# A change to a kernel

A Trainium2 kernel in raw Bass. Each change is traced through the code before it is run; then its result is given, and at the end why.

## The inputs

From the reference program:

~~~python
kernel_name = 'mk_vit_tower_d1_tok_img768_r4_3629e8'
~~~

The reference program's inputs, by name, type and shape:

~~~text
x: float32 [8, 3, 128, 128]
L0_tok_W: float32 [192, 768]
L0_tok_b: float32 [192]
L0_attn_Wq: float32 [192, 192]
L0_attn_bq: float32 [192]
L0_attn_Wk: float32 [192, 192]
L0_attn_bk: float32 [192]
L0_attn_Wv: float32 [192, 192]
L0_attn_bv: float32 [192]
L0_attn_Wo: float32 [192, 192]
L0_attn_bo: float32 [192]
L0_ffn_gate_w: float32 [32, 192]
L0_ffn_W1: float32 [32, 192, 512]
L0_ffn_b1: float32 [32, 512]
L0_ffn_W2: float32 [32, 512, 512]
L0_ffn_b2: float32 [32, 512]
L0_ffn_W3: float32 [32, 512, 64]
L0_ffn_b3: float32 [32, 64]
L0_ffn_Wl: float32 [32, 64, 192]
L0_ffn_bl: float32 [32, 192]
~~~

## The kernel

This version passes the check below. Parts that the changes do not touch are left out, as marked.

~~~python
from contextlib import ExitStack
import concourse.bass as bass
from concourse import mybir
F32 = mybir.dt.float32
BF16 = mybir.dt.bfloat16
I32 = mybir.dt.int32
U32 = mybir.dt.uint32
ALU = mybir.AluOpType
ACT = mybir.ActivationFunctionType
AX = mybir.AxisListType
P = 128
TOKENS, D = 512, 192
TILES = TOKENS // P
SEQ = 64
FEAT = 768
KT = FEAT // P
HEADS, HD = 12, 16
D0, D1 = 128, 64
H0, H1 = D0 // HD, D1 // HD
HP = HEADS // 2
VC = 2 * (HD + 1)
E, HID, BOT = 32, 512, 64
HT = HID // P
# ... lines 24 to 43 stand in the diff
            return ctx.enter_context(nc.sbuf_tensor(name, shape, dt))
        def sem(name):
            return ctx.enter_context(nc.semaphore(name))
        ring = sb("ring", [P, RING, WC])
        cst = sb("cst", [P, NC_])
        def const(i):
            return cst[:, C_AT[i]:C_AT[i + 1]]
# ... lines 51 to 56 left out
        g0, g1 = sb("g0", [P, E]), sb("g1", [D1, E])
# ... lines 58 to 64 left out
        trib = sb("trib", [P, P], BF16)
        onesb = sb("onesb", [P, P], BF16)
        halfneg = sb("halfneg", [P, 1])
        h = sb("h", [P, TILES, D])
        stats = sb("stats", [P, TILES, 6])
        mv = sb("mv", [P, TILES, 2])
        rstd = sb("rstd", [P, TILES])
# ... lines 72 to 78 left out
        kx0 = sb("kx0", [P, 2, 2, H0 * SEQ])
        kx1 = sb("kx1", [P, 2, 2, H1 * SEQ])
# ... lines 81 to 83 left out
        prob = sb("prob", [P, 2, HEADS * SEQ])
        pT = sb("pT", [P, 2, HP * P])
        rden = sb("rden", [P, 2, HEADS])
# ... lines 87 to 130 stand in the diff
        s_lo = [sem(f"s_lo{i}") for i in range(RING)]
        s_hi = [sem(f"s_hi{i}") for i in range(RING)]
# ... lines 133 to 162 stand in the diff
                sp.dma_start(ring[:, s, 0:LO], experts_d[pair, :, 0:LO]).then_inc(s_lo[s], 16)
            def load_hi(pair, s):
                sp.dma_start(ring[:, s, LO:WC], experts_d[pair, :, LO:WC]).then_inc(s_hi[s], 16)
            def load_rows(unit_, s):
                sp.dma_start(xs[:, s, :], by_unit[:, bass.ds(unit_, 1), :].rearrange("p u c -> p (u c)"))\
                    .then_inc(s_xs[s], 16)
            by_unit = slots_d.rearrange("(u p) c -> p u c", p=P)
            sp.dma_start(xp[:, 0, :], xp_d[0]).then_inc(s_xp[0], 16)
            sp.dma_start(wt[:], wt_d).then_inc(s_wt, 16)
            sp.dma_start(cst[:], consts_d).then_inc(s_cst, 16)
            sp.dma_start(rows[:], rows_d.partition_broadcast(P)).then_inc(s_rows, 16)
            sp.dma_start(xp[:, 1, :], xp_d[1]).then_inc(s_xp[1], 16)
            sp.dma_start(wqk0[:], wqk_d[0:D0]).then_inc(s_wqkv, 16)
            sp.dma_start(wqk1[:], wqk_d[D0:D]).then_inc(s_wqkv, 16)
            sp.dma_start(wv0[:], wv_d[0:D0]).then_inc(s_wqkv, 16)
            sp.dma_start(wv1[:], wv_d[D0:D]).then_inc(s_wqkv, 16)
# ... lines 179 to 181 left out
            for t in range(2, TILES):
                sp.dma_start(xp[:, t, :], xp_d[t]).then_inc(s_xp[t], 16)
            for dst, src in ((wo0[:], wo_d[0:D0]), (wo1[:], wo_d[D0:D]), (g0[:], gate_d[0:D0]),
                             (g1[:], gate_d[D0:D]), (b12[:], b12_d), (b3[:], b3_d), (bl[:], bl_d)):
                sp.dma_start(dst, src).then_inc(s_late, 16)
            for u in range(RING):
# ... lines 188 to 227 stand in the diff
            def done(ins, signal):
                ins.then_inc(signal, 1)
                finished.append(signal)
                pool.wait_ge(signal, finished.count(signal))
            done(pool.memset(vbd[:], 0.0), s_set)
            vr = vbd[:].rearrange("p t i (c v) -> p (t i c) v", v=VC)
            done(pool.memset(vr[0:64, :, HD:HD + 1], 1.0), s_set)
            done(pool.memset(vr[64:P, :, VC - 1:VC], 1.0), s_set)
# ... lines 236 to 247 stand in the diff
                done(pool.tensor_tensor(rstd[:, t:t + 1], rstd[:, t:t + 1], halfneg[:], ALU.pow), ready)
            def ln1(t):
                inverse_root(t, st1, rs1)
            def rope_cos(t):
# ... lines 252 to 258 left out
            def hbo_add(t):
                pool.wait_ge(xn_done, t + 1)
# ... lines 261 to 302 stand in the diff
            act.activation(identb[:], ident, ACT.Copy)
# ... lines 304 to 310 stand in the diff
                act.activation(dst[0:D1, t % 2, 1, :], src_bank[0:D1, P:2 * P], ACT.Copy).then_inc(done, 1)
            def xn_t(t):
# ... lines 313 to 315 left out
            def q_t(t):
                if t >= 2:
                    act.wait_ge(sc_ps, t - 1)
# ... lines 319 to 325 left out
            def exp_s(t):
# ... lines 327 to 329 left out
                act.activation(prob[:, t % 2, :], ssub[:], ACT.Exp).then_inc(exp_done, 1)
            def p_t(t):
                if t >= 2:
                    act.wait_ge(pv_ps, t - 1)
                act.wait_ge(pt_ps, t + 1)
                act.activation(pT[:, t % 2, 0:4 * P], bank[2][:], ACT.Copy)
                act.activation(pT[:, t % 2, 4 * P:6 * P], bank[3][:, 0:2 * P], ACT.Copy).then_inc(pt_done, 1)
            def att_t(t):
# ... lines 338 to 357 stand in the diff
            def copy_2(u):
                act.wait_ge(l2_ps, u + 1)
                act.activation(pre2[:], bank[2][:], ACT.Copy).then_inc(c2_done, 1)
# ... lines 361 to 366 left out
            def unit(u, more):
                copy_2(u)
                if more:
                    copy_1(u + 1)
                gelu_2(u)
                if more:
                    gelu_1(u + 1)
# ... lines 374 to 378 left out
            act.wait_ge(xlist_done, 1)
            extra = act.value_load(xlist[0:1, EXTRA:EXTRA + 1], min_val=0, max_val=EXTRA)
# ... lines 381 to 387 left out
        def _(dve):
            chain = [0]
            def link(ins):
                chain[0] += 1
                ins.then_inc(s_v, 1)
                dve.wait_ge(s_v, chain[0])
            def ln1_a(t):
                dve.wait_ge(embedded, t + 1)
                ins = dve.tensor_tensor(h[:, t, :], bank[t % 2][:, 0:D], rows[:, 0:D], ALU.add)
                ins.then_inc(h_done, 1)
                dve.wait_ge(h_done, t + 1)
                link(dve.bn_stats(stats[:, t, :], h[:, t, :]))
                dve.bn_aggr(mv[:, t, :], stats[:, t, :]).then_inc(st1, 1)
            def ln1_b(t):
                dve.wait_ge(rs1, t + 1)
                if t >= 2:
                    dve.wait_ge(xnt_ps, t - 1)
                dve.wait_ge(st1, t + 1)
                dve.tensor_scalar(xn[:, t % 2, :], h[:, t, :], mv[:, t, 0:1], rstd[:, t:t + 1],
                                  ALU.subtract, ALU.mult).then_inc(xn_done, 1)
            def qkv(t):
# ... lines 409 to 414 left out
                for half in range(2):
                    q = slice(64 * half, 64 * half + 64)
                    c = (HD + 1) * half
                    last = dve.tensor_tensor(
                        vbd[q, t].rearrange("p i (c v) -> p i c v", v=VC)[:, :, :, c:c + HD],
                        bank[5][q, 0:2 * HP * HD].rearrange("p (i c d) -> p i c d", i=2, d=HD),
# ... lines 421 to 426 stand in the diff
                dst = rsin[:].rearrange("p (a n d) -> p a n d", a=2, d=HD)
                sin = const(C_SIN).rearrange("p (a d) -> p a d", a=2).unsqueeze(2)\
# ... lines 429 to 437 left out
                dve.tensor_tensor(rot[:, t % 2, :], rcos[:, t % 2, :], rsin[:], ALU.add).then_inc(rot_done, 1)
            def keys(t):
                dve.wait_ge(kt_ps, t + 1)
                if t >= 2:
                    dve.wait_ge(sc_ps, t - 1)
# ... lines 443 to 447 left out
                last.then_inc(kx0_done, 1)
            def scores(t):
                dve.wait_ge(sc_ps, t + 1)
# ... lines 451 to 459 left out
                dve.tensor_tensor(out[:, H0:HEADS, :], s1, m[:, H0:HEADS].unsqueeze(2).to_broadcast([P, H1, SEQ]),
                                  ALU.subtract).then_inc(sub_done, 1)
            def attend(t):
                dve.wait_ge(pv_ps, t + 1)
                pv = bank[4][:, 0:HP * VC].rearrange("p (n v) -> p n v", v=HD + 1)
                if t >= 2:
                    dve.wait_ge(at_ps, t - 1)
                link(dve.reciprocal(rden[:, t % 2, :], pv[:, :, HD]))
                dve.tensor_tensor(att[:, t % 2, :].rearrange("p (n d) -> p n d", d=HD), pv[:, :, 0:HD],
                                  rden[:, t % 2, :].unsqueeze(2).to_broadcast([P, HEADS, HD]), ALU.mult)\
                    .then_inc(att_done, 1)
            def ln2_a(t):
                dve.wait_ge(wo_ps, t + 1)
                dve.wait_ge(hbo_done, t + 1)
                link(dve.tensor_tensor(h2[:, t, :], bank[0][:, 0:D], h[:, t, :], ALU.add))
                link(dve.bn_stats(stats[:, t, :], h2[:, t, :]))
                dve.bn_aggr(mv[:, t, :], stats[:, t, :]).then_inc(st2, 1)
# ... lines 477 to 535 stand in the diff
            link(dve.tensor_tensor(a, pairs[:, :, 0], pairs[:, :, 1], ALU.max))
            link(dve.tensor_scalar(a, a, 1.0, -1.0, ALU.max, ALU.add))
            src, dst, shift = a, b, 1
            while shift < UNITS:
                dve.tensor_copy(dst[:, 0:shift], src[:, 0:shift])
# ... lines 541 to 546 stand in the diff
            link(dve.tensor_tensor(base, base, const(C_PAIR), ALU.subtract))
            for e in range(2):
# ... lines 549 to 579 stand in the diff
            for t in range(TILES):
                last = dve.tensor_tensor(y0[:, t, :], bank[t // 2 + 2][:, (t % 2) * D:(t % 2 + 1) * D],
                                         h2[:, t, :], ALU.add)
            last.then_inc(y0_done, 1)
# ... lines 584 to 588 left out
            def add_bias(u, pair, k, out, bank_, ready, done):
                dve.wait_ge(ready, u + 1)
                dve.tensor_tensor(out[:].rearrange("p (k s) -> p k s", s=CAP),
                                  bank_[:].rearrange("p (k s) -> p k s", s=CAP),
                                  pair_bias(pair, k).to_broadcast([P, 2 * HT, CAP]), ALU.add).then_inc(done, 1)
            def pair_bias(pair, k):
                return b12[:, bass.ds(pair, 1), k, :].rearrange("p u k -> p (u k)").unsqueeze(2)
            def bottle(u, pair):
                dve.wait_ge(l3_ps, u + 1)
                for half in range(2):
# ... lines 599 to 628 stand in the diff
                with dve.Fori(0, extra) as j:
                    pair = dve.value_load(xlist[0:1, bass.ds(j, 1)], min_val=0, max_val=UNITS - 1)
                    u = j + UNITS
                    rows_in(u, 0)
# ... lines 633 to 640 stand in the diff
            def channels_t(src, out_bank):
                tr(out_bank[:, 0:P], src[:, 0:D0], ident)
                return tr(out_bank[0:D1, P:2 * P], src[:, D0:D], ident)
            def embed(t):
# ... lines 645 to 651 left out
            def xn_t(t):
# ... lines 653 to 655 left out
                channels_t(xn[:, t % 2, :], bank[2]).then_inc(xnt_ps, 1)
            def qkv(t):
                if t >= 1:
                    pe.wait_ge(qkb_done, t)
                    pe.wait_ge(v_done, t)
# ... lines 661 to 671 left out
            def qk_t(t):
# ... lines 673 to 680 left out
            def scores(t):
# ... lines 682 to 701 left out
            def p_t(t):
# ... lines 703 to 708 left out
            def values(t):
                if t == 0:
                    pe.wait_ge(qkb_done, TILES)
                else:
                    pe.wait_ge(att_done, t)
                pe.wait_ge(v_done, t + 1)
# ... lines 715 to 721 left out
                last.then_inc(pv_ps, 1)
            def att_t(t):
                pe.wait_ge(kx1_done, TILES) if t == 0 else pe.wait_ge(at_done, t)
                pe.wait_ge(att_done, t + 1)
                channels_t(att[:, t % 2, :], bank[6]).then_inc(at_ps, 1)
            def project(t):
# ... lines 728 to 730 left out
                else:
                    pe.wait_ge(st2, t)
                pe.wait_ge(at_done, t + 1)
                mm(bank[0][:, 0:D], attT[:, t % 2, 0, :], wo0[:], start=True, stop=False)
                mm(bank[0][:, 0:D], attT[0:D1, t % 2, 1, :], wo1[:], start=False, stop=True).then_inc(wo_ps, 1)
# ... lines 736 to 762 stand in the diff
            for t in range(TILES):
                last = tr(bank[6][0:E, t * P:(t + 1) * P], wd[:, t, :], ident)
            last.then_inc(wdt_ps, 1)
            pe.wait_ge(wdt_done, 1)
# ... lines 767 to 769 left out
            last.then_inc(bl_ps, 1)
            def rows_t(u, s, arrived):
# ... lines 772 to 774 left out
                tr(bank[0][:, P:2 * P], xs[:, s, D1:D], ident).then_inc(x_ps, 1)
            def w1(s, c):
# ... lines 777 to 784 left out
            def hidden_t(u, pre, out_bank, ready, done):
# ... lines 786 to 788 left out
                last.then_inc(done, 1)
# ... lines 790 to 799 left out
            def layer_3(u, s):
                pe.wait_ge(g2_done, u + 1)
                for half in range(2):
                    q = slice(64 * half, 64 * half + 64)
                    for k in range(HT):
                        c = LO + W2C + (half * HT + k) * BOT
                        last = mm(bank[5][q, 0:CAP], ring[:, s, c:c + BOT], h2T[:, k, q], start=k == 0,
                                  stop=k == HT - 1)
# ... lines 808 to 814 stand in the diff
                def arrival(ahead):
                    return (g + (s + ahead) // RING) * 16 + 16
                layer_2(u, s, arrival(0))
                if more:
                    nxt = (s + 1) % RING
                    layer_1(u + 1, nxt, nxt % 2, arrival(1))
                hidden_t(u, pre2, bank[4], c2_done, tb_ps)
                if more:
                    hidden_t(u + 1, pre1, bank[3], c1_done, ta_ps)
                layer_3(u, s)
                if more2:
                    rows_t(u + 2, (s + 2) % RING, arrival(2))
                layer_4(u, s)
            pe.wait_ge(y0_done, 1)
# ... lines 829 to 838 left out
            extra = pe.value_load(xlist[0:1, EXTRA:EXTRA + 1], min_val=0, max_val=EXTRA)
# ... lines 840 to 850 left out
def kernel(**inputs):
# ... lines 852 to 862 left out
    w1 = a["L0_ffn_W1"].reshape(UNITS, 2, D, HID)
    tails = np.concatenate([w1[:, 0, 0:D1], w1[:, 1, D0:D]], 1)
    w2 = a["L0_ffn_W2"].reshape(UNITS, 2, HT, P, HID).transpose(0, 3, 1, 2, 4).reshape(UNITS, P, W2C)
# ... lines 866 to 873 left out
    def put(i, v):
        c[:, C_AT[i]:C_AT[i + 1]] = v
# ... lines 876 to 884 left out
    put(C_COS, np.concatenate([cos2 * scale, cos2], 1))
    put(C_SIN, np.concatenate([sin2 * scale, sin2], 1))
# ... lines 887 to 895 stand in the diff
              "bl": a["L0_ffn_bl"]}
    arrays = {f"in_{k}": np.ascontiguousarray(v) for k, v in arrays.items()}
# ... lines 898 to 903 left out
~~~

## The check

Each version is built for the chip and then run in the instruction-level simulator with its race detector on. The run must end, and the outputs must be finite and agree with the reference within bounds. A version can fail by a data race, a semaphore race, a deadlock, NaN or inf, wrong values, a read of memory that it has not written, or a refusal by the build. The simulator fills memory that was never written with NaN and refuses most reads of bytes that still belong to an earlier tile.

## Change 1, to the kernel above

~~~diff
--- before.py
+++ after.py
@@ -24,20 +24,24 @@
 UNITS = E // 2
 CAP = 64
 EXTRA = 2 * TOKENS // CAP
-ROW = D + 2
+NOWHERE = float(1 << 20)
 RING = 4
 W1C, W2C, W3C = 3 * HID, 2 * HT * HID, 2 * HT * BOT
 LO, HI = W1C, W2C + W3C + D
 WC = LO + HI
 EPS = 1e-5
-C_ID, C_TRI, C_CAUS, C_COS, C_SIN, C_M0, C_M1, C_IOTA, C_OFFA, C_OFFB, C_TOK, C_PAIR = range(12)
-C_COLS = [P, P, SEQ, 2 * HD, 2 * HD, H0, H1, E, 1, 1, TILES + 1, UNITS]
+LAG = 3.0
+(AT_LN1, AT_XNT, AT_QKV, AT_BIAS, AT_ROPE, AT_QKT, AT_SCORES, AT_SOFT, AT_PT, AT_VALUES, AT_ATT,
+ AT_PROJECT, AT_LN2, AT_X2T, AT_GATE, AT_CHOOSE, AT_RANK, AT_SLOT) = (
+    2.5, 5, 6, 8.5, 9.5, 12, 15, 16.5, 19, 21, 23, 26, 28, 30, 32, 33, 35, 36)
+C_ID, C_TRI, C_CAUS, C_COS, C_SIN, C_M0, C_M1, C_IOTA, C_PAIR = range(9)
+C_COLS = [P, P, SEQ, 2 * HD, 2 * HD, H0, H1, E, UNITS]
 C_AT = [sum(C_COLS[:i]) for i in range(len(C_COLS) + 1)]
 NC_ = C_AT[-1]
 def vit_layer(nc, xp_d, wt_d, wqk_d, wv_d, wo_d, gate_d, rows_d, bv_d, consts_d, experts_d,
               b12_d, b3_d, bl_d, out_d):
-    slots_d = nc.dram_tensor("slots_d", ((UNITS + EXTRA) * P, ROW), F32, kind="Internal").ap()
-    sums_d = nc.dram_tensor("sums_d", (TOKENS + P, D), F32, kind="Internal").ap()
+    slots_d = nc.dram_tensor("slots_d", ((UNITS + EXTRA) * P, D), F32, kind="Internal").ap()
+    results_d = nc.dram_tensor("results_d", ((UNITS + EXTRA) * P, D), F32, kind="Internal").ap()
     ctx = ExitStack()
     with ctx:
         def sb(name, shape, dt=F32):
@@ -87,44 +91,45 @@
         att = sb("att", [P, 2, D])
         attT = sb("attT", [P, 2, 2, P])
         h2 = sb("h2", [P, TILES, D])
-        row1 = sb("row1", [P, TILES, ROW])
-        row2 = sb("row2", [P, TILES, ROW])
+        xn2 = sb("xn2", [P, TILES, D])
         xn2T = sb("xn2T", [P, 2, 2, P])
         lg = sb("lg", [P, TILES, E])
-        gs = sb("gs", [P, TILES, E])
-        ge = sb("ge", [P, TILES, E])
-        prb = sb("prb", [P, TILES, E])
         s4 = sb("s4", [P, 8, TILES])
         top = sb("top", [P, TILES, 8])
         topi = sb("topi", [P, TILES, 8], U32)
         topf = sb("topf", [P, TILES, 2])
-        oh1, oh2 = sb("oh1", [P, TILES, E]), sb("oh2", [P, TILES, E])
+        oh = sb("oh", [P, TILES, 2, E])
         ohb = sb("ohb", [P, TILES, E], BF16)
-        ranki = sb("ranki", [P, TILES, E], I32)
-        rtmp = kx0[:].rearrange("p a i n -> p (a i n)")[:, 0:6 * TILES * E].rearrange("p (n c) -> p n c", n=6)
-        sl1, sl2 = sb("sl1", [P, TILES], I32), sb("sl2", [P, TILES], I32)
-        cnt = sb("cnt", [P, E])
+        rtmp = kx0[:].rearrange("p a i n -> p (a i n)")
+        ohr = rtmp[:, 0:TILES * 2 * E].rearrange("p (t k e) -> p t k e", t=TILES, k=2)
+        gs, ge, prb, wd = (rtmp[:, i * P:(i + 1) * P].rearrange("p (t e) -> p t e", e=E) for i in range(2, 6))
+        rank2 = sb("rank2", [P, TILES, 2])
+        slot2 = sb("slot2", [P, 5, TILES, 2])
+        rounds = sb("rounds", [P, TILES, 2], I32)
+        first_sl = sb("first_sl", [P, TILES, 2], I32)
+        spill_sl = sb("spill_sl", [P, TILES, 2], I32)
+        sl = sb("sl", [P, TILES, 2], I32)
+        w12 = sb("w12", [P, 2, TILES])
         cnti = sb("cnti", [P, E], I32)
         xtra = sb("xtra", [P, 6, UNITS])
         bext = sb("bext", [P, E])
         xcount = sb("xcount", [1, EXTRA])
         xlist = sb("xlist", [1, EXTRA + 1], I32)
-        wd = sb("wd", [P, TILES, E])
         y0 = prob[:, 0, :].rearrange("p (t d) -> p t d", t=TILES)
         wdT = prob[0:E, 1, 0:TILES * P].rearrange("p (t n) -> p t n", t=TILES)
         xtab = prob[0:1, 1, TILES * P:TILES * P + EXTRA * UNITS].rearrange("p (j u) -> p j u", j=EXTRA)
-        blank = sb("blank", [P, ROW])
-        xs = kx1[:].rearrange("p a i n -> p (a i n)")[:, 0:RING * ROW].rearrange("p (s c) -> p s c", s=RING)
+        blank = sb("blank", [P, D])
+        xs = kx1[:].rearrange("p a i n -> p (a i n)")[:, 0:RING * D].rearrange("p (s c) -> p s c", s=RING)
         after_wt = wt[:].rearrange("p k d -> p (k d)")
         xm = after_wt[:, 0:2 * P].rearrange("p (b s) -> p b s", b=2)
-        ob = after_wt[:, 2 * P:2 * P + 2 * D].rearrange("p (b d) -> p b d", b=2)
+        ob = after_wt[:, 2 * P:2 * P + RING * D].rearrange("p (b d) -> p b d", b=RING)
+        picked = rtmp[:, 0:2 * TILES * D].rearrange("p (t k d) -> p t k d", t=TILES, k=2)
         xt = sb("xt", [P, 2, P])
         pre1, pre2, hb1, hb2, h1T_, h2T_ = (
             xp[:].rearrange("p t k -> p (t k)")[:, i * HID:(i + 1) * HID] for i in range(6))
         h1T, h2T = (v.rearrange("p (k s) -> p k s", k=HT) for v in (h1T_, h2T_))
         zbd = sb("zbd", [P, P])
         held = sb("held", [1, 1])
-        ixa, ixb = sb("ixa", [P, 2], I32), sb("ixb", [P, 2], I32)
         bank = [ctx.enter_context(nc.psum_tensor(f"bank{i}", [P, 512], F32)) for i in range(8)]
         s_xp = [sem(f"s_xp{t}") for t in range(TILES)]
         s_wt, s_cst, s_rows, s_wqkv, s_late = map(sem, ("s_wt", "s_cst", "s_rows", "s_wqkv", "s_late"))
@@ -133,30 +138,30 @@
         s_set = sem("s_set")
         s_cast = sem("s_cast")
         s_v = sem("s_v")
-        s_blank, s_scat, s_add, s_out = map(sem, ("s_blank", "s_scat", "s_add", "s_out"))
+        s_blank, s_scat, s_spill, s_out = map(sem, ("s_blank", "s_scat", "s_spill", "s_out"))
         s_xs = [sem(f"s_xs{i}") for i in range(RING)]
         (embedded, h_done, st1, rs1, xn_done, xnt_ps, xnt_done, qk_ps, v_ps, qkb_done, cos_done, v_done,
          rot_done, qt_ps, kt_ps, qt_done, kx1_done, kx0_done, sc_ps, sub_done, exp_done, pt_ps, pt_done,
-         pv_ps, att_done, at_ps, at_done, wo_ps, hbo_done, st2, rs2, xn2_done, row2_done, x2_ps, x2_done,
-         lg_ps, lg_done) = (sem(n) for n in (
+         pv_ps, att_done, at_ps, at_done, wo_ps, hbo_done, st2, rs2, xn2_done, x2_ps, x2_done,
+         lg_ps, lg_done, out_done) = (sem(n) for n in (
              "embedded h_done st1 rs1 xn_done xnt_ps xnt_done qk_ps v_ps qkb_done cos_done v_done "
              "rot_done qt_ps kt_ps qt_done kx1_done kx0_done sc_ps sub_done exp_done pt_ps pt_done "
-             "pv_ps att_done at_ps at_done wo_ps hbo_done st2 rs2 xn2_done row2_done x2_ps x2_done "
-             "lg_ps lg_done").split())
-        gsub, gexp, oh_done, rank_ps, slot_done, xlist_done, wd_done, wdt_ps, wdt_done, bl_ps, y0_done = (
-            sem(n) for n in ("gsub gexp oh_done rank_ps slot_done xlist_done wd_done wdt_ps wdt_done "
+             "pv_ps att_done at_ps at_done wo_ps hbo_done st2 rs2 xn2_done x2_ps x2_done "
+             "lg_ps lg_done out_done").split())
+        gsub, gexp, oh_done, rank_ps, rank_read, first_done, slot_done, xlist_done, wd_done, wdt_ps, wdt_done, bl_ps, y0_done = (
+            sem(n) for n in ("gsub gexp oh_done rank_ps rank_read first_done slot_done xlist_done wd_done wdt_ps wdt_done "
                              "bl_ps y0_done").split())
         (x_ps, x_done, l1_ps, c1_done, ta_ps, a1_done, g1_done, l2_ps, c2_done, tb_ps, a2_done, g2_done,
          l3_ps, z_done, o_ps, o_done) = (sem(n) for n in (
              "x_ps x_done l1_ps c1_done ta_ps a1_done g1_done l2_ps c2_done tb_ps a2_done g2_done "
              "l3_ps z_done o_ps o_done").split())
-        s_held, s_sums = sem("s_held"), sem("s_sums")
+        s_ob = [sem(f"s_ob{i}") for i in range(RING)]
+        s_pick = sem("s_pick")
         s_pool = sem("s_pool")
         block = ctx.enter_context(nc.Block())
-        def nothing(t):
-            pass
-        def in_step(step, stages):
-            return [(fn, step - s) for s, fn in reversed(list(enumerate(stages))) if 0 <= step - s < TILES]
+        def in_order(stages):
+            return [(fn, t) for _, t, fn in sorted(((t * LAG + at, t, fn) for fn, at in stages for t in range(TILES)),
+                                                   key=lambda x: x[:2])]
         @block.sync
         def _(sp):
             def load_lo(pair, s):
@@ -188,40 +193,53 @@
                 load_lo(u, u)
                 load_hi(u, u)
                 if u == 1:
-                    sp.wait_ge(s_set, 11)
-                    sp.dma_start(slots_d.rearrange("(u p) c -> p u c", p=P),
-                                 blank[:].unsqueeze(1).to_broadcast([P, UNITS + EXTRA, ROW])).then_inc(s_blank, 16)
+                    sp.wait_ge(s_set, 10)
+                    for i in range(0, UNITS + EXTRA, UNITS):
+                        sp.dma_start(by_unit[:, i:i + UNITS, :], blank[:].unsqueeze(1).to_broadcast([P, UNITS, D]))\
+                            .then_inc(s_blank, 16)
             sp.wait_ge(s_scat, 16 * 2 * TILES)
             for u in range(RING):
                 load_rows(u, u)
-            sp.dma_start(sums_d[TOKENS:TOKENS + P, :], blank[:, 0:D]).then_inc(s_sums, 16)
-            sp.wait_ge(y0_done, 1)
-            for t in range(0, TILES, 2):
-                sp.dma_start(sums_d.rearrange("(t p) d -> p t d", p=P)[:, t:t + 2, :], y0[:, t:t + 2, :])\
-                    .then_inc(s_sums, 16)
+            def store(unit_, s):
+                sp.dma_start(results_d.rearrange("(u p) c -> p u c", p=P)[:, bass.ds(unit_, 1), :]
+                             .rearrange("p u c -> p (u c)"), ob[:, s, :]).then_inc(s_ob[s], 16)
             with sp.Fori(1, UNITS // RING) as g:
                 for s in range(RING):
                     before = g * RING + (s - RING + 1)
                     sp.wait_ge(l1_ps, before)
                     load_lo(g * RING + s, s)
                     sp.wait_ge(o_done, before)
+                    store(g * RING + (s - RING), s)
                     load_rows(g * RING + s, s)
                     load_hi(g * RING + s, s)
             sp.wait_ge(xlist_done, 1)
             extra = sp.value_load(xlist[0:1, EXTRA:EXTRA + 1], min_val=0, max_val=EXTRA)
+            sp.wait_ge(o_done, UNITS - RING + 1)
+            store(UNITS - RING, 0)
             with sp.If(extra > 0):
                 pair = sp.value_load(xlist[0:1, 0:1], min_val=0, max_val=UNITS - 1)
-                sp.wait_ge(o_done, UNITS - RING + 1)
-                load_rows(UNITS, 0)
                 load_lo(pair, 0)
                 load_hi(pair, 0)
+                sp.wait_ge(s_spill, 16 * 2 * TILES)
+                load_rows(UNITS, 0)
+            for s in range(1, RING):
+                sp.wait_ge(o_done, UNITS - RING + 1 + s)
+                store(UNITS - RING + s, s)
             with sp.If(extra > 1):
                 with sp.Fori(1, extra) as j:
                     pair = sp.value_load(xlist[0:1, bass.ds(j, 1)], min_val=0, max_val=UNITS - 1)
                     sp.wait_ge(o_done, j + UNITS)
+                    store(j + (UNITS - 1), 0)
                     load_rows(j + UNITS, 0)
                     load_lo(pair, 0)
                     load_hi(pair, 0)
+            with sp.If(extra > 0):
+                sp.wait_ge(o_done, extra + UNITS)
+                store(extra + (UNITS - 1), 0)
+            for t in range(TILES):
+                sp.wait_ge(out_done, t + 1)
+                sp.dma_start(out_d.rearrange("(t p) d -> p t d", p=P)[:, t, :], y0[:, t, :]).then_inc(s_out, 16)
+            sp.wait_ge(s_out, 16 * TILES)
         @block.gpsimd
         def _(pool):
             finished = []
@@ -236,12 +254,12 @@
             done(pool.memset(halfneg[:], -0.5), s_set)
             done(pool.memset(qT[D1:P, :, 1, :], 0.0), s_set)
             done(pool.memset(kx1[D1:P], 0.0), s_set)
-            done(pool.memset(blank[:, 0:D + 1], 0.0), s_set)
+            done(pool.memset(blank[:], 0.0), s_set)
             done(pool.memset(onesb[:], 1.0), s_set)
             done(pool.memset(xt[:], 0.0), s_set)
             done(pool.memset(zbd[:], 0.0), s_set)
-            pool.wait_ge(s_cst, 16)
-            done(pool.tensor_copy(blank[:, D + 1:ROW], const(C_TOK)[:, TILES:TILES + 1]), s_set)
+            for s in range(RING):
+                done(pool.memset(held[:], 0.0), s_ob[s])
             def inverse_root(t, stat, ready):
                 pool.wait_ge(stat, t + 1)
                 done(pool.tensor_scalar(rstd[:, t:t + 1], mv[:, t, 1:2], EPS, None, ALU.add), s_pool)
@@ -261,42 +279,38 @@
                 done(pool.tensor_tensor(h[:, t, :], h[:, t, :], rows[:, 3 * D:4 * D], ALU.add), hbo_done)
             def ln2(t):
                 inverse_root(t, st2, rs2)
+            def dispatch(t):
+                pool.wait_ge(first_done, t + 1)
+                pool.wait_ge(xn2_done, t + 1)
+                if t == 0:
+                    pool.wait_ge(s_blank, 32)
+                for k in range(2):
+                    pool.indirect_dma_start(slots_d, bass.IndirectOffsetOnAxis(ap=first_sl[:, t, k:k + 1], axis=0),
+                                            xn2[:, t, :], None, bounds_check=UNITS * P - 1, oob_is_err=False)\
+                        .then_inc(s_scat, 16)
             pool.wait_ge(s_rows, 16)
             pool.wait_ge(s_cst, 16)
-            for step in range(TILES + 8):
-                for stage, t in in_step(step, [ln1, nothing, rope_cos, hbo_add, nothing, nothing, nothing,
-                                               nothing, ln2]):
-                    stage(t)
-            pool.wait_ge(s_blank, 16)
-            pool.wait_ge(row2_done, TILES)
-            pool.wait_ge(slot_done, 2)
-            for sl, row in ((sl1, row1), (sl2, row2)):
-                for t in range(TILES):
-                    pool.indirect_dma_start(slots_d, bass.IndirectOffsetOnAxis(ap=sl[:, t:t + 1], axis=0),
-                                            row[:, t, :], None).then_inc(s_scat, 16)
-            def sums_free(adds, holds):
-                pool.wait_ge(s_held, holds)
-                pool.wait_ge(s_add, adds)
-                pool.tensor_tensor(held[:], halfneg[0:1, :], halfneg[0:1, :], ALU.add).then_inc(s_held, 1)
-            def add_rows(u, b):
-                pool.wait_ge(o_done, u + 1)
-                for k, ix in enumerate((ixa, ixb)):
-                    sums_free(u * 32 + 16 * k, u * 2 + (k + 1))
-                    pool.indirect_dma_start(sums_d, bass.IndirectOffsetOnAxis(ap=ix[:, b:b + 1], axis=0),
-                                            ob[:, b, :], None, compute_op=ALU.add).then_inc(s_add, 16)
-            pool.memset(held[:], 0.0).then_inc(s_held, 1)
-            pool.wait_ge(s_sums, 48)
-            with pool.Fori(0, UNITS // 2) as g:
-                for b in range(2):
-                    add_rows(g * 2 + b, b)
+            for stage, t in in_order([(ln1, AT_LN1), (rope_cos, AT_ROPE), (hbo_add, AT_ROPE + 1), (ln2, AT_LN2),
+                                      (dispatch, AT_SLOT)]):
+                stage(t)
             pool.wait_ge(xlist_done, 1)
             extra = pool.value_load(xlist[0:1, EXTRA:EXTRA + 1], min_val=0, max_val=EXTRA)
             with pool.If(extra > 0):
-                with pool.Fori(0, extra) as j:
-                    add_rows(j + UNITS, 0)
-            sums_free(extra * 32 + UNITS * 32, extra * 2 + (UNITS * 2 + 1))
-            pool.dma_start(out_d, sums_d[0:TOKENS, :]).then_inc(s_out, 16)
-            pool.wait_ge(s_out, 16)
+                for t in range(TILES):
+                    for k in range(2):
+                        pool.indirect_dma_start(slots_d, bass.IndirectOffsetOnAxis(ap=spill_sl[:, t, k:k + 1], axis=0),
+                                                xn2[:, t, :], None, bounds_check=(UNITS + EXTRA) * P - 1,
+                                                oob_is_err=False).then_inc(s_spill, 16)
+            for s in range(1, RING):
+                pool.wait_ge(s_ob[s], 1 + 16 * (UNITS // RING))
+            pool.wait_ge(s_ob[0], extra * 16 + (1 + 16 * (UNITS // RING)))
+            pool.tensor_tensor(held[:], halfneg[0:1, :], halfneg[0:1, :], ALU.add).then_inc(s_pool, 1)
+            pool.wait_ge(y0_done, 1)
+            for t in range(TILES):
+                for k in range(2):
+                    pool.indirect_dma_start(picked[:, t, k, :], None, results_d,
+                                            bass.IndirectOffsetOnAxis(ap=sl[:, t, k:k + 1], axis=0))\
+                        .then_inc(s_pick, 16)
         @block.scalar
         def _(act):
             act.wait_ge(s_cst, 16)
@@ -304,7 +318,7 @@
             act.activation(trib[:], const(C_TRI), ACT.Copy)
             act.activation(causb[:], const(C_CAUS).unsqueeze(1).to_broadcast([P, H0, SEQ]),
                            ACT.Copy).then_inc(s_cast, 1)
-            act.wait_ge(s_set, 11)
+            act.wait_ge(s_set, 10)
             def copies(dst, src_bank, t, ready, done):
                 act.wait_ge(ready, t + 1)
                 act.activation(dst[:, t % 2, 0, :], src_bank[:, 0:P], ACT.Copy)
@@ -338,20 +352,15 @@
                 if t >= 2:
                     act.wait_ge(wo_ps, t - 1)
                 copies(attT, bank[6], t, at_ps, at_done)
-            def rows2(t):
-                act.wait_ge(xn2_done, t + 1)
-                act.activation(row2[:, t, 0:D], row1[:, t, 0:D], ACT.Copy).then_inc(row2_done, 1)
             def xn2_t(t):
                 if t >= 2:
                     act.wait_ge(lg_ps, t - 1)
                 copies(xn2T, bank[2], t, x2_ps, x2_done)
-                rows2(t)
-            for step in range(TILES + 10):
-                for stage, t in in_step(step, [nothing, xn_t, nothing, q_t, exp_s, p_t, nothing, att_t,
-                                               nothing, xn2_t, nothing]):
-                    stage(t)
+            for stage, t in in_order([(xn_t, AT_XNT), (q_t, AT_QKT), (exp_s, AT_SOFT), (p_t, AT_PT),
+                                      (att_t, AT_ATT), (xn2_t, AT_X2T)]):
+                stage(t)
             act.wait_ge(gsub, 1)
-            act.activation(ge[:], gs[:], ACT.Exp).then_inc(gexp, 1)
+            act.activation(ge, gs, ACT.Exp).then_inc(gexp, 1)
             def copy_1(u):
                 act.wait_ge(l1_ps, u + 1)
                 act.activation(pre1[:], bank[1][:], ACT.Copy).then_inc(c1_done, 1)
@@ -421,6 +430,7 @@
                         bv[q, :].rearrange("p (c d) -> p c d", d=HD).unsqueeze(1)
                         .to_broadcast([64, 2, HP, HD]), ALU.add)
                 last.then_inc(v_done, 1)
+            def rope(t):
                 dve.wait_ge(qkb_done, t + 1)
                 half_ = HD // 2
                 src = qkb[:, t % 2, :].rearrange("p (a n d) -> p a n d", a=2, d=HD)
@@ -477,59 +487,43 @@
             def ln2_b(t):
                 dve.wait_ge(rs2, t + 1)
                 dve.wait_ge(st2, t + 1)
-                dve.tensor_scalar(row1[:, t, 0:D], h2[:, t, :], mv[:, t, 0:1], rstd[:, t:t + 1],
+                dve.tensor_scalar(xn2[:, t, :], h2[:, t, :], mv[:, t, 0:1], rstd[:, t:t + 1],
                                   ALU.subtract, ALU.mult).then_inc(xn2_done, 1)
-            def logits(t):
+            iota = const(C_IOTA)
+            def choose(t):
                 dve.wait_ge(lg_ps, t + 1)
-                dve.tensor_copy(lg[:, t, :], bank[4][:, 0:E]).then_inc(lg_done, 1)
-            def first(t):
-                ln1_a(t)
-                ln1_b(t)
-            def second(t):
-                ln2_a(t)
-                ln2_b(t)
+                dve.tensor_copy(lg[:, t, :], bank[5][:, 0:E]).then_inc(lg_done, 1)
+                dve.wait_ge(lg_done, t + 1)
+                link(dve.max(top[:, t, :], lg[:, t, :]))
+                link(dve.max_index(topi[:, t, :], top[:, t, :], lg[:, t, :]))
+                link(dve.tensor_copy(topf[:, t, :], topi[:, t, 0:2]))
+                link(dve.tensor_tensor(oh[:, t], iota.unsqueeze(1).to_broadcast([P, 2, E]),
+                                       topf[:, t, :].unsqueeze(2).to_broadcast([P, 2, E]), ALU.is_equal))
+                dve.tensor_tensor(ohb[:, t, :], oh[:, t, 0, :], oh[:, t, 1, :], ALU.add).then_inc(oh_done, 1)
+            def place(t):
+                dve.wait_ge(rank_ps, t + 1)
+                if t == 0:
+                    dve.wait_ge(sc_ps, TILES)
+                dve.tensor_tensor(ohr[:, t], bank[7][:, 0:E].unsqueeze(1).to_broadcast([P, 2, E]),
+                                  oh[:, t], ALU.mult).then_inc(rank_read, 1)
+                dve.wait_ge(rank_read, t + 1)
+                link(dve.tensor_reduce(rank2[:, t, :], ohr[:, t], AX.X, ALU.add))
+                dve.tensor_scalar(slot2[:, 0, t, :], rank2[:, t, :], float(CAP), NOWHERE, ALU.is_ge, ALU.mult)
+                link(dve.scalar_tensor_tensor(slot2[:, 1, t, :], topf[:, t, :], float(CAP), rank2[:, t, :],
+                                              ALU.mult, ALU.add))
+                dve.tensor_tensor(first_sl[:, t, :], slot2[:, 0, t, :], slot2[:, 1, t, :], ALU.add)\
+                    .then_inc(first_done, 1)
             dve.wait_ge(s_rows, 16)
             dve.wait_ge(s_cst, 16)
-            dve.wait_ge(s_set, 11)
+            dve.wait_ge(s_set, 10)
             dve.wait_ge(s_wqkv, 96)
-            for step in range(TILES + 10):
-                for stage, t in in_step(step, [first, nothing, qkv, keys, scores, nothing, attend, nothing,
-                                               second, nothing, logits]):
-                    stage(t)
-            dve.wait_ge(lg_done, TILES)
-            m, z, rz, den, w1, w2, sf = (s4[:, i, :] for i in range(7))
-            wide = [P, TILES, E]
-            link(dve.tensor_reduce(m, lg[:], AX.X, ALU.max))
-            dve.tensor_tensor(gs[:], lg[:], m.unsqueeze(2).to_broadcast(wide), ALU.subtract).then_inc(gsub, 1)
-            dve.wait_ge(gexp, 1)
-            link(dve.tensor_reduce(z, ge[:], AX.X, ALU.add))
-            link(dve.reciprocal(rz, z))
-            link(dve.tensor_tensor(prb[:], ge[:], rz.unsqueeze(2).to_broadcast(wide), ALU.mult))
-            for t in range(TILES):
-                last = dve.max(top[:, t, :], prb[:, t, :])
-            link(last)
-            for t in range(TILES):
-                last = dve.max_index(topi[:, t, :], top[:, t, :], prb[:, t, :])
-            link(last)
-            link(dve.tensor_copy(topf[:], topi[:, :, 0:2]))
-            iota = const(C_IOTA)
-            for k, oh in enumerate((oh1, oh2)):
-                last = dve.tensor_tensor(oh[:], iota.unsqueeze(1).to_broadcast(wide),
-                                         topf[:, :, k:k + 1].to_broadcast(wide), ALU.is_equal)
-            link(last)
-            dve.tensor_tensor(ohb[:], oh1[:], oh2[:], ALU.add).then_inc(oh_done, 1)
-            link(dve.tensor_tensor(den, top[:, :, 0], top[:, :, 1], ALU.add))
-            link(dve.tensor_scalar(den, den, 1e-20, None, ALU.add))
-            link(dve.reciprocal(rz, den))
-            dve.tensor_tensor(w1, top[:, :, 0], rz, ALU.mult)
-            link(dve.tensor_tensor(w2, top[:, :, 1], rz, ALU.mult))
-            tok = const(C_TOK)[:, 0:TILES]
-            for row, w in ((row1, w1), (row2, w2)):
-                dve.tensor_copy(row[:, :, D], w)
-                last = dve.tensor_copy(row[:, :, D + 1], tok)
-            link(last)
-            dve.wait_ge(rank_ps, 2)
-            link(dve.tensor_scalar(cnti[:], bank[5][:, 0:E], float(CAP - 1), None, ALU.add))
+            for stage, t in in_order([(ln1_a, AT_LN1), (ln1_b, AT_XNT - 0.5), (qkv, AT_BIAS), (rope, AT_ROPE),
+                                      (keys, AT_QKT), (scores, AT_SOFT), (attend, AT_ATT - 0.5), (ln2_a, AT_LN2),
+                                      (ln2_b, AT_X2T - 0.5), (choose, AT_CHOOSE), (place, AT_SLOT)]):
+                stage(t)
+            wide, both = [P, TILES, E], [P, TILES, 2, E]
+            dve.wait_ge(rank_ps, TILES + 1)
+            link(dve.tensor_scalar(cnti[:], bank[4][:, 0:E], float(CAP - 1), None, ALU.add))
             link(dve.tensor_scalar(cnti[:], cnti[:], 6, None, ALU.logical_shift_right))
             pairs = cnti[:].rearrange("p (u e) -> p u e", e=2)
             a, b, base, incl = (xtra[:, i, :] for i in range(4))
@@ -541,6 +535,12 @@
                 link(dve.tensor_tensor(dst[:, shift:UNITS], src[:, shift:UNITS], src[:, 0:UNITS - shift], ALU.add))
                 src, dst, shift = dst, (incl if dst is b else b), shift * 2
             incl_ = src
+            link(dve.tensor_tensor(xtab, incl_[0:1, :].unsqueeze(1).to_broadcast([1, EXTRA, UNITS]),
+                                   iota[0:1, 0:EXTRA].unsqueeze(2).to_broadcast([1, EXTRA, UNITS]), ALU.is_le))
+            link(dve.tensor_reduce(xcount[:], xtab, AX.X, ALU.add))
+            link(dve.tensor_scalar(xcount[:], xcount[:], float(UNITS - 1), None, ALU.min))
+            dve.tensor_copy(xlist[:, 0:EXTRA], xcount[:])
+            link(dve.tensor_copy(xlist[:, EXTRA:EXTRA + 1], incl_[0:1, UNITS - 1:UNITS]))
             base = xtra[:, 4, :]
             dve.memset(base[:, 0:1], 0.0)
             link(dve.tensor_copy(base[:, 1:UNITS], incl_[:, 0:UNITS - 1]))
@@ -549,31 +549,38 @@
                 last = dve.tensor_scalar(bext[:].rearrange("p (u e) -> p u e", e=2)[:, :, e], base,
                                          float(UNITS - 1), float(P), ALU.add, ALU.mult)
             link(last)
-            rank = bank[7][:, 0:TILES * E]
-            tmp = [rtmp[:, i, :].rearrange("p (t e) -> p t e", e=E) for i in range(6)]
-            rk = rank.rearrange("p (t e) -> p t e", e=E)
-            dve.tensor_copy(ranki[:], rk)
-            link(dve.tensor_scalar(tmp[0], rk, float(CAP), None, ALU.is_ge))
-            dve.tensor_scalar(ranki[:], ranki[:], 6, 6, ALU.logical_shift_right, ALU.logical_shift_left)
-            link(dve.tensor_tensor(tmp[1], tmp[0], bext[:].unsqueeze(1).to_broadcast(wide), ALU.mult))
-            link(dve.tensor_tensor(tmp[2], rk, tmp[1], ALU.add))
-            link(dve.tensor_tensor(tmp[3], tmp[2], ranki[:], ALU.add))
-            link(dve.scalar_tensor_tensor(tmp[4], iota.unsqueeze(1).to_broadcast(wide), float(CAP), tmp[3],
-                                          ALU.mult, ALU.add))
-            for k, (oh, sl) in enumerate(((oh1, sl1), (oh2, sl2))):
-                link(dve.tensor_tensor(tmp[5], tmp[4], oh[:], ALU.mult))
-                link(dve.tensor_reduce(sf, tmp[5], AX.X, ALU.add))
-                dve.tensor_copy(sl[:], sf).then_inc(slot_done, 1)
-                dve.wait_ge(slot_done, k + 1)
-            link(dve.tensor_tensor(xtab, incl_[0:1, :].unsqueeze(1).to_broadcast([1, EXTRA, UNITS]),
-                                   iota[0:1, 0:EXTRA].unsqueeze(2).to_broadcast([1, EXTRA, UNITS]), ALU.is_le))
-            link(dve.tensor_reduce(xcount[:], xtab, AX.X, ALU.add))
-            link(dve.tensor_scalar(xcount[:], xcount[:], float(UNITS - 1), None, ALU.min))
-            dve.tensor_copy(xlist[:, 0:EXTRA], xcount[:])
-            dve.tensor_copy(xlist[:, EXTRA:EXTRA + 1], incl_[0:1, UNITS - 1:UNITS]).then_inc(xlist_done, 1)
-            dve.tensor_tensor(tmp[0], oh1[:], w1.unsqueeze(2).to_broadcast(wide), ALU.mult)
-            link(dve.tensor_tensor(tmp[1], oh2[:], w2.unsqueeze(2).to_broadcast(wide), ALU.mult))
-            dve.tensor_tensor(wd[:], tmp[0], tmp[1], ALU.add).then_inc(wd_done, 1)
+            beyond, plain, jump, round_, away = (slot2[:, i] for i in range(5))
+            dve.tensor_copy(rounds[:], rank2[:])
+            link(dve.tensor_tensor(ohr, bext[:].unsqueeze(1).unsqueeze(1).to_broadcast(both), oh[:], ALU.mult))
+            dve.tensor_scalar(rounds[:], rounds[:], 6, 6, ALU.logical_shift_right, ALU.logical_shift_left)
+            dve.tensor_scalar(beyond, rank2[:], float(CAP), None, ALU.is_ge)
+            link(dve.tensor_reduce(jump, ohr, AX.X, ALU.add))
+            link(dve.tensor_tensor(round_, rounds[:], jump, ALU.add))
+            dve.tensor_scalar(away, beyond, -NOWHERE, NOWHERE, ALU.mult, ALU.add)
+            link(dve.tensor_tensor(round_, round_, beyond, ALU.mult))
+            link(dve.tensor_tensor(plain, plain, round_, ALU.add))
+            dve.tensor_copy(sl[:], plain)
+            dve.tensor_tensor(spill_sl[:], plain, away, ALU.add).then_inc(xlist_done, 1)
+            m, z, rz, den = (s4[:, i, :] for i in range(4))
+            m = top[:, :, 0]
+            dve.tensor_tensor(gs, lg[:], m.unsqueeze(2).to_broadcast(wide), ALU.subtract).then_inc(gsub, 1)
+            dve.wait_ge(gexp, 1)
+            link(dve.tensor_reduce(z, ge, AX.X, ALU.add))
+            link(dve.reciprocal(rz, z))
+            link(dve.tensor_tensor(prb, ge, rz.unsqueeze(2).to_broadcast(wide), ALU.mult))
+            link(dve.tensor_tensor(ohr, prb.unsqueeze(2).to_broadcast(both), oh[:], ALU.mult))
+            for k in range(2):
+                last = dve.tensor_reduce(w12[:, k, :], ohr[:, :, k, :], AX.X, ALU.add)
+            link(last)
+            link(dve.tensor_tensor(den, w12[:, 0, :], w12[:, 1, :], ALU.add))
+            link(dve.tensor_scalar(den, den, 1e-20, None, ALU.add))
+            link(dve.reciprocal(rz, den))
+            link(dve.tensor_tensor(w12[:], w12[:], rz.unsqueeze(1).to_broadcast([P, 2, TILES]), ALU.mult))
+            for k in range(2):
+                last = dve.tensor_tensor(ohr[:, :, k, :], oh[:, :, k, :], w12[:, k, :].unsqueeze(2)
+                                         .to_broadcast(wide), ALU.mult)
+            link(last)
+            dve.tensor_tensor(wd, ohr[:, :, 0, :], ohr[:, :, 1, :], ALU.add).then_inc(wd_done, 1)
             dve.wait_ge(wdt_ps, 1)
             dve.tensor_copy(prob[0:E, 1, 0:TILES * P], bank[6][0:E, :]).then_inc(wdt_done, 1)
             dve.wait_ge(bl_ps, 1)
@@ -599,30 +606,28 @@
                     q = slice(64 * half, 64 * half + 64)
                     last = dve.tensor_scalar(zbd[q, q], bank[5][q, 0:CAP], b3[q, bass.ds(pair, 1)], None, ALU.add)
                 last.then_inc(z_done, 1)
-            def results(u, s, b):
+            def results(u, s, sent):
                 dve.wait_ge(o_ps, u + 1)
-                dve.wait_ge(s_held, u * 2)
-                dve.tensor_scalar(ixa[:, b:b + 1], xs[:, s, D + 1:ROW], const(C_OFFA), None, ALU.max)
-                dve.tensor_scalar(ixb[:, b:b + 1], xs[:, s, D + 1:ROW], const(C_OFFB), None, ALU.max)
-                dve.tensor_scalar(ob[:, b, :], bank[6][:, 0:D], xs[:, s, D:D + 1], None, ALU.mult)\
-                    .then_inc(o_done, 1)
-            def unit(u, s, more, more2):
+                dve.wait_ge(s_ob[s], sent)
+                dve.tensor_copy(ob[:, s, :], bank[6][:, 0:D]).then_inc(o_done, 1)
+            def unit(g, s, more, more2):
+                u = g * RING + s
                 add_bias(u, u, 1, hb2, bank[4], tb_ps, a2_done)
                 if more:
                     add_bias(u + 1, u + 1, 0, hb1, bank[3], ta_ps, a1_done)
                 bottle(u, u)
                 if more2:
                     rows_in(u + 2, s % 2)
-                results(u, s, s % 2)
+                results(u, s, g * 16 + 1)
             dve.wait_ge(s_late, 16 * 7)
             rows_in(0, 0)
             rows_in(1, 1)
             add_bias(0, 0, 0, hb1, bank[3], ta_ps, a1_done)
             with dve.Fori(0, UNITS // RING - 1) as g:
                 for s in range(RING):
-                    unit(g * RING + s, s, True, True)
+                    unit(g, s, True, True)
             for s in range(RING):
-                unit(UNITS - RING + s, s, s + 1 < RING, s + 2 < RING)
+                unit(UNITS // RING - 1, s, s + 1 < RING, s + 2 < RING)
             dve.wait_ge(xlist_done, 1)
             extra = dve.value_load(xlist[0:1, EXTRA:EXTRA + 1], min_val=0, max_val=EXTRA)
             with dve.If(extra > 0):
@@ -633,8 +638,13 @@
                     add_bias(u, pair, 0, hb1, bank[3], ta_ps, a1_done)
                     add_bias(u, pair, 1, hb2, bank[4], tb_ps, a2_done)
                     bottle(u, pair)
-                    dve.wait_ge(s_add, u * 32)
-                    results(u, 0, 0)
+                    results(u, 0, j * 16 + (1 + 16 * (UNITS // RING)))
+            for t in range(TILES):
+                dve.wait_ge(s_pick, 16 * 2 * (t + 1))
+                for k in range(2):
+                    last = dve.scalar_tensor_tensor(y0[:, t, :], picked[:, t, k, :], w12[:, k, t:t + 1], y0[:, t, :],
+                                                    ALU.mult, ALU.add)
+                    last.then_inc(out_done, 1) if k else link(last)
         @block.tensor
         def _(pe):
             mm, tr = nc.tensor.matmul, nc.tensor.transpose
@@ -736,27 +746,31 @@
             def xn2_t(t):
                 pe.wait_ge(pt_done, TILES) if t == 0 else pe.wait_ge(x2_done, t)
                 pe.wait_ge(xn2_done, t + 1)
-                channels_t(row1[:, t, 0:D], bank[2]).then_inc(x2_ps, 1)
+                channels_t(xn2[:, t, :], bank[2]).then_inc(x2_ps, 1)
             def gate(t):
-                pe.wait_ge(att_done, TILES) if t == 0 else pe.wait_ge(lg_done, t)
+                pe.wait_ge(v_done, TILES) if t == 0 else pe.wait_ge(lg_done, t)
                 pe.wait_ge(x2_done, t + 1)
-                mm(bank[4][:, 0:E], xn2T[:, t % 2, 0, :], g0[:], start=True, stop=False)
-                mm(bank[4][:, 0:E], xn2T[0:D1, t % 2, 1, :], g1[:], start=False, stop=True).then_inc(lg_ps, 1)
+                o = bank[5][:, 0:E]
+                mm(o, xn2T[:, t % 2, 0, :], g0[:], start=True, stop=False)
+                mm(o, xn2T[0:D1, t % 2, 1, :], g1[:], start=False, stop=True).then_inc(lg_ps, 1)
+            def rank(t):
+                pe.wait_ge(kx0_done, TILES) if t == 0 else pe.wait_ge(rank_read, t)
+                pe.wait_ge(oh_done, t + 1)
+                o = bank[7][:, 0:E]
+                for t2 in range(t + 1):
+                    last = mm(o, trib[:] if t2 == t else onesb[:], ohb[:, t2, :], start=t2 == 0, stop=t2 == t)
+                last.then_inc(rank_ps, 1)
             pe.wait_ge(s_wt, 16)
             pe.wait_ge(s_cst, 16)
             pe.wait_ge(s_wqkv, 96)
-            for step in range(TILES + 10):
-                for stage, t in in_step(step, [embed, xn_t, qkv, qk_t, scores, p_t, values, att_t, project,
-                                               xn2_t, gate]):
-                    stage(t)
-            pe.wait_ge(oh_done, 1)
+            for stage, t in in_order([(embed, 0), (xn_t, AT_XNT), (qkv, AT_QKV), (qk_t, AT_QKT), (scores, AT_SCORES),
+                                      (p_t, AT_PT), (values, AT_VALUES), (att_t, AT_ATT), (project, AT_PROJECT),
+                                      (xn2_t, AT_X2T), (gate, AT_GATE), (rank, AT_RANK)]):
+                stage(t)
+            pe.wait_ge(att_done, TILES)
             for t in range(TILES):
-                o = bank[7][:, t * E:(t + 1) * E]
-                for t2 in range(t + 1):
-                    last = mm(o, trib[:] if t2 == t else onesb[:], ohb[:, t2, :], start=t2 == 0, stop=t2 == t)
-            last.then_inc(rank_ps, 1)
-            for t in range(TILES):
-                last = mm(bank[5][:, 0:E], onesb[:], ohb[:, t, :], start=t == 0, stop=t == TILES - 1)
+                last = mm(bank[4][:, 0:E], onesb[:], ohb[:, t, :], start=t == 0,
+                          stop=t == TILES - 1)
             last.then_inc(rank_ps, 1)
             pe.wait_ge(wd_done, 1)
             pe.wait_ge(at_done, TILES)
@@ -808,7 +822,6 @@
                 last.then_inc(l3_ps, 1)
             def layer_4(u, s):
                 pe.wait_ge(z_done, u + 1)
-                pe.wait_ge(o_done, u)
                 mm(bank[6][:, 0:D], zbd[:], ring[:, s, WC - D:WC], start=True, stop=True).then_inc(o_ps, 1)
             def unit(g, s, more, more2):
                 u = g * RING + s
@@ -887,9 +900,6 @@
     put(C_M0, (p // HD)[:, None] == np.arange(H0)[None, :])
     put(C_M1, (p // HD)[:, None] == np.arange(H1)[None, :])
     put(C_IOTA, np.arange(E)[None, :])
-    put(C_OFFA, np.where(p < 64, 0.0, TOKENS + p)[:, None])
-    put(C_OFFB, np.where(p < 64, TOKENS + p, 0.0)[:, None])
-    put(C_TOK, p[:, None] + P * np.arange(TILES + 1)[None, :])
     put(C_PAIR, np.arange(UNITS)[None, :])
     arrays = {"xp": x, "wt": wt, "wqk": wqk, "wv": wv, "wo": a["L0_attn_Wo"].T, "gate": a["L0_ffn_gate_w"].T,
               "rows": rows, "bv": bv, "consts": c, "experts": experts, "b12": b12, "b3": b3,
~~~

### Trace

1. Inventory, in diff order.
 - Constants: `ROW` goes. `NOWHERE`, `LAG` and the `AT_*` times arrive, three constant columns are dropped, and `slots_d` and `results_d` become D wide.
 - Buffers: `row1/row2` become `xn2`; `oh`, `rank2`, `slot2`, `first_sl`, `spill_sl`, `sl` and `w12` are new. `ohr, gs, ge, prb, wd, picked` alias `kx0`; `xs` is on `kx1`, and `ob` has four slots on `wt`.
 - Semaphores: `s_spill`, `out_done`, `rank_read`, `first_done`, `s_ob[4]`, `s_pick`. `in_order` replaces `in_step`.
 - SP: two blank DMAs, a `store` per unit, the output at the end. Pool: `dispatch`, spill scatters, eight gathers.
 - ACT: `rows2` removed. DVE: `rope` split, `choose`, `place`, new slot arithmetic, `results`, final combine.
 - PE: gate in bank 5, rank in bank 7 per tile, counts in bank 4, the `o_done` wait dropped in `layer_4`. Host: three puts removed.

2. Do the aliases fit? `kx0` holds 2*2*8*64 = 2048 columns; `ohr` takes 0:256, `gs..wd` 256:768, `picked` 0:1536. `kx1` holds 1024 and `xs` needs 768. `wt` holds 1152 and `ob` ends at 256+768 = 1024. All fit. The first `ohr` write follows `dve.wait_ge(sc_ps, TILES)`, after the last score reads of `kx0`. `picked` is written after `y0_done`, which follows PE's reads of `wd`.

3. Is `s_set` still right? Three sets on `vbd`, then halfneg, qT, kx1, blank, onesb, xt and zbd make 10. The waits say 10. The blank DMAs cover 0:16 and 16:32 units, and `s_blank` is awaited at 32, the total.

4. Can the new order deadlock?
 - PE values(0) at 21 needs qkb_done 4, from DVE qkv(3) at 17.5.
 - att_t(0) at 23 needs kx1_done 4, from ACT q_t(3) at 21.
 - xn2_t(0) at 30 needs pt_done 4, from ACT p_t(3) at 28.
 - project(1) at 29 needs st2 of 1, from ln2_a(0) at 28.
 - att_t(2) on ACT at 29 needs wo_ps 1, from PE at 26.
 - rank(0) at 35 needs oh_done 1, from choose(0) at 33; place(0) at 36 needs rank(0). At the tie of 36, place(0) precedes choose(1).
 
 Each printed wait points to an earlier time, so no cycle appears. The waits of `scores`, `p_t` and the head of `project` are left out.

5. Banks. Gate(0) writes bank 5 after v_done 4, and gate(t) after lg_done t. Rank(0) writes bank 7 after kx0_done 4, and rank(t) after `rank_read` t, incremented by the read itself. Counts go to bank 4 after att_done 4. DVE reads them before wd_done, which PE awaits before later work.

6. Does `layer_4` lose its guard on bank 6? PE writes unit u after z_done u+1. That increment is on `bottle(u)`, which DVE runs after `results(u-1)`, the bank 6 reader. DVE is strict FIFO, so the read is behind z_done. For u = 0 the earlier reader is the `wdT` copy, covered by `wdt_done`.

7. Slot arithmetic. Expert e, rank r < 64: topf*64 + r, first_sl inside 2048 rows. For r ≥ 64, first_sl gains 2^20 and is skipped by the bound. In the tail `plain` adds (rounds + jump): with r = 70, rounds = 64 and jump = (base+15-pair)*128, giving unit 16+base, half kept, row 6. `spill_sl` is plain there and 2^20 beyond otherwise. `xlist_done` sits on the last write, after `sl`. The weights are softmax values of the chosen pair, renormalised. Values agree.

8. `s_ob[s]`. Pool adds 1, waited at once; no store can have been issued yet. `results` at g = 0 waits 1; at g = 1, 17, after one store; at g = 3, 49, after stores of units s, 4+s and 8+s. After the tail, 65. Extra j waits 65+16j; SP stored j more. Only one store per slot is in flight, because DVE rewrites the slot after the wait and SP stores after o_done. The Trainium skill's DMA page (Bandwidth & Descriptors) asks for a semaphore at 0 at first DMA use, which this bends; the values themselves remain unambiguous.

9. DRAM. `results_d` is gathered after all `s_ob` totals: 65 for s = 1..3 and 65+16*extra for s = 0. Spill scatters run beside `load_rows(0..15)`, but write rows ≥ 2048 while those loads read rows below; unit 16 loads after s_spill 128. Disjoint by address.

10. The gathers. Pool issues eight, t = 0..3 and k = 0..1, with no wait between them, each `.then_inc(s_pick, 16)`. DVE runs `dve.wait_ge(s_pick, 16 * 2 * (t + 1))`: 32, 64, 96, 128. Is 32 proof that gathers (0,0) and (0,1) have landed? The DMA page says each of up to 16 SDMA engines posts its own +1, and two DMAs in flight on one semaphore can fill the count for each other. With gather (0,1) at 12 of 16, gather (1,0) can supply 4, and the count is 32. DVE then reads `picked[:, 0, 1, :]` while engines still write it. Nothing else orders these: `y0_done` precedes the issue, and DVE has no other wait. Only the wait at 128 is a full total.

11. s_late, s_wqkv, s_scat, s_spill, s_blank and s_out are awaited only at their totals; loads wanted singly have semaphores of their own (such as `s_xp[t]` and `s_xs[s]`), and so do the stores (`s_ob[s]`). `s_pick` alone is awaited part-way with later DMAs outstanding.

12. Remaining: `out_done` is incremented on k = 1 after a linked k = 0, and SP stores y0[t] after it, with s_out awaited at its total 64. That closes.

13. Weighing. The alias layout, order, banks and slot numbers hold. The one open fault is the `s_pick` wait at 32, 64 and 96, which increments of later gathers can meet. It would be reported as a semaphore race, with the read of `picked` as its data-race face. The doubt is whether the detector treats gathers of one Pool queue as completing in order; the spill scatters beside row loads are a lesser doubt. The forecast is a semaphore race at the first `s_pick` wait.

Verdict before the run: it fails with a semaphore race (chance of passing: 36 in 100).

### Result

The version failed with a semaphore race.

~~~text
SemaphoreRace: DVE (I-1349) waits for semaphore $198 s_pick >= 32, which can be met by Pool (I-495) (incremented it to 16), Pool (I-498) (incremented it to 32) and also by Pool (I-513) (incremented it to 112), Pool (I-516) (incremented it to 128): on hardware the wait may pass after either.
~~~

## Trying a fix

Step 10 found this fault. In the message, DVE I-1349 is its wait on `s_pick` for 32; Pool I-495 and I-498, at 16 and 32, are tile 0's gathers, while I-513 and I-516, at 112 and 128, are tile 3's. Each tile needs a count no other tile's gathers can raise.

~~~diff
--- before.py
+++ after.py
@@ -157,5 +157,5 @@
              "l3_ps z_done o_ps o_done").split())
         s_ob = [sem(f"s_ob{i}") for i in range(RING)]
-        s_pick = sem("s_pick")
+        s_pick = [sem(f"s_pick{t}") for t in range(TILES)]
         s_pool = sem("s_pool")
         block = ctx.enter_context(nc.Block())
@@ -311,5 +311,5 @@
                     pool.indirect_dma_start(picked[:, t, k, :], None, results_d,
                                             bass.IndirectOffsetOnAxis(ap=sl[:, t, k:k + 1], axis=0))\
-                        .then_inc(s_pick, 16)
+                        .then_inc(s_pick[t], 16)
         @block.scalar
         def _(act):
@@ -641,5 +641,5 @@
                     results(u, 0, j * 16 + (1 + 16 * (UNITS // RING)))
             for t in range(TILES):
-                dve.wait_ge(s_pick, 16 * 2 * (t + 1))
+                dve.wait_ge(s_pick[t], 16 * 2)
                 for k in range(2):
                     last = dve.scalar_tensor_tensor(y0[:, t, :], picked[:, t, k, :], w12[:, k, t:t + 1], y0[:, t, :],
~~~

Each `s_pick[t]` receives exactly two increments of 16 and is awaited at 32, its total, so both gathers of the tile must have landed and no later gather can help. The gathers stay in flight together, into disjoint parts of `picked`. Three more semaphores are needed; the old one was number 198, against 256 in all. A fault hidden until now, such as the spill scatters beside the row loads, remains the smaller risk. Chance of passing: 87 in 100.

The patched version passed the check.

The pass confirms the cause of the try: with a semaphore per tile, 32 is a full total and DVE cannot read a tile before both its gathers have landed. This cures the fault and gives up no overlap, since all eight gathers stay in flight; the cost is three semaphores. No later fault appeared, the spill scatters beside the row loads included. The patched version was not run on a chip.

## Why change 1 failed

The rule that decides the case: on a semaphore that only DMAs raise, a wait for at least a count is raced by an increment that it does not count and that is ordered neither after the wait nor after the increments it counts. Gathers issued without a wait or an explicit drain between them are not ordered across engines. The message applies this rule, and step 10's page of the Trainium skill agrees.

A chip could be harmed (not run): DVE could combine stale bytes of `picked`, giving wrong output. The blamed lines are absent from the kernel before the change, which waits on `s_add` before each new accumulating scatter.

The trace in hindsight. Step 10 decided it, and step 11 rightly found `s_pick` to be the exception on the printed lines, though two of the loads behind the `s_wqkv` total of 96 stand in left-out lines.

Step 4 is too strong where it says that each printed wait points to an earlier time. Several point to the same time, such as ACT `xn2_t(0)` at 30 on `x2_ps` from PE `xn2_t(0)` at 30, or Pool `dispatch(0)` at 36 on `first_done` from `place(0)` at 36. Those producers do not wait for their consumers in turn, so its finding of no cycle stands. Step 1 counts three constant columns dropped, but they are three constants, seven columns wide. Neither slip touches the verdict.

The result settles the doubt of step 13 whether gathers of one Pool queue would count as completing in order: they do not. The patched version keeps the preset of `s_ob` and passes, so the check accepts it; a chip's view of it is not known. It also keeps the spill scatters beside the row loads, the lesser doubt of step 13, and the check reports nothing there.

To carry over. For each wait for at least a count, find the increments that it does not count. On a semaphore that only DMAs raise, each of them has to be ordered after the wait or after the increments that the wait counts. Several DMAs issued with no wait or explicit drain between them have no such order, so a threshold below the total they can add does not show which of them landed; wait for the total, or give each group that is awaited alone its own semaphore.
